# A change to a kernel

A Trainium2 kernel in raw Bass. Each change is traced through the code before it is run; then its result is given, and at the end why.

## The inputs

From the reference program:

~~~python
kernel_name = 'mk_recurrent_d2_jaxref_r8_859c8b'
~~~

The reference program's inputs, by name, type and shape:

~~~text
L0_attn_x: float32 [2, 1024, 256]
L0_attn_Wqk: float32 [256, 256]
L0_attn_bqk: float32 [256]
L0_attn_Wv: float32 [256, 256]
L0_attn_bv: float32 [256]
L0_attn_Wu: float32 [256, 256]
L0_attn_bu: float32 [256]
L0_attn_Wo: float32 [256, 256]
L0_attn_bo: float32 [256]
L0_attn_ln_g: float32 [256]
L0_attn_ln_b: float32 [256]
L0_ffn_norm_w: float32 [256]
L0_ffn_gate_w: float32 [32, 256]
L0_ffn_w13: float32 [32, 256, 256]
L0_ffn_w2: float32 [32, 128, 256]
L0_ffn_shared_gate_w: float32 [256, 128]
L0_ffn_shared_up_w: float32 [256, 128]
L0_ffn_shared_down_w: float32 [128, 256]
L1_attn_W_xproj: float32 [160, 256]
L1_attn_W_dt: float32 [256, 128]
L1_attn_b_dt: float32 [256]
L1_attn_A_log: float32 [256, 16]
L1_attn_D_param: float32 [256]
L1_ffn_sw1: float32 [341, 256]
L1_ffn_sw2: float32 [256, 341]
L1_ffn_sw3: float32 [341, 256]
L1_ffn_ew1: float32 [8, 341, 256]
L1_ffn_ew2: float32 [8, 256, 341]
L1_ffn_ew3: float32 [8, 341, 256]
L1_ffn_wr: float32 [8, 256]
~~~

## The kernel

This version passes the check below. Parts that the changes do not touch are left out, as marked.

~~~python
from contextlib import ExitStack
import concourse.bass as bass
from concourse import mybir
F32 = mybir.dt.float32
BF16 = mybir.dt.bfloat16
I32 = mybir.dt.int32
U32 = mybir.dt.uint32
ALU = mybir.AluOpType
ACT = mybir.ActivationFunctionType
AX_X = mybir.AxisListType.X
P = 128
D = 256
KD = D // P
BATCH, SEQ = 2, 1024
TOK = BATCH * SEQ
NT = TOK // P
HEAD = 16
E0, K0 = 32, 4
CAP0 = 2 * TOK * K0 // E0
I0 = 128
E1, K1 = 8, 2
H1 = D * 4 // 3
HB = -(-H1 // 3)
H1P = 3 * HB
N_STATE = 16
RANK = 128
EPS_LN = 1e-5
EPS_RMS = 1e-6
DROPPED = float(1 << 20)
def routed_tiles(experts, choices, multiple):
    n = (TOK * choices + experts * (P - 1)) // P
    return -(-n // multiple) * multiple
UNROLL = 4
# ... lines 34 to 36 left out
TILES1 = NT + R1
# ... lines 38 to 43 left out
BLOCKS_BK = [(b, k) for b in range(BATCH) for k in range(KD)]
UNITS = N_STATE * BATCH * KD
def later(t, k):
    assert isinstance(t, int) or t.min_val >= k, (t.min_val, k)
    return not isinstance(t, int) or t >= k
def pipeline(eng, n, unroll, *stages, pause=None):
    peel = 1 if min(lead for lead, _ in stages) >= 0 else 2
    def step(i, c):
        for lead, f in stages:
            if not isinstance(i, int) or 0 <= i + lead < n:
                f(i + lead, (c + lead) % unroll)
    for i in range(-max(lead for lead, _ in stages), peel * unroll):
        step(i, i)
    last = n - unroll
    cut = pause[0] // unroll if pause else peel
    for lo, hi in ((peel, cut), (cut, last // unroll)):
        if hi > lo:
            with eng.Fori(lo, hi, 1) as block:
                for c in range(unroll):
                    step(block * unroll + c, c)
        if pause and lo == peel:
            pause[1]()
    for i in range(last, n - min(lead for lead, _ in stages)):
        step(i, i)
def two_layers(nc, x, w_qvu, b_qvu, w_o, rows4, gate0, moe0, moe1, w_xproj, w_dt, per_channel, wr, out):
    rows0 = rows1 = nc.dram_tensor("rows", [TILES0 * P, D], F32, kind="Internal").ap()
    outs0 = nc.dram_tensor("outs0", [TILES0 * P, D], F32, kind="Internal").ap()
    outs1 = nc.dram_tensor("outs1", [TILES1 * P, D], F32, kind="Internal").ap()
    with ExitStack() as ctx:
        def sb(name, shape, dt=F32):
            return ctx.enter_context(nc.sbuf_tensor(name, shape, dt))
        def sem(name):
            return ctx.enter_context(nc.semaphore(name))
        class Area:
            def __init__(self, tensor, at=0):
                self.tensor, self.at = tensor, at
# ... lines 80 to 93 left out
        W = sb("W", [P, SLOTS0 * WIDTH0])
        X = sb("X", [P, NT, D])
        AR_H = sb("AR_H", [P, NT * D])
        AR_T = sb("AR_T", [P, NT * D])
        AR_U = sb("AR_U", [P, NT * D])
        R = sb("R", [P, 6144])
        H = AR_H[:, :].rearrange("p (t d) -> p t d", t=NT)
        U = AR_U[:, :].rearrange("p (t d) -> p t d", t=NT)
        XT = AR_T[:, :].rearrange("p (k n) -> p k n", k=KD)
        DELTA = AR_H[:, :].rearrange("p (k n) -> p k n", k=KD)
        DU = AR_U[:, :].rearrange("p (k n) -> p k n", k=KD)
        MB_SIZE = 1024 + 512 + 2 * H1P + 2 * 3 * P + 1024
        MB = Area(sb("MB", [P, MB_SIZE]))
        ROWS = MB.take(4, D)
        ROWS_T = MB.take(2, D)
        HID = MB.take(2, H1P)
        HID_T = MB.take(2, 3 * P)
        OUTS = MB.take(4, D)
        MC = Area(MB.tensor)
        DIAG = MC.take(2, K0 * P)
        BASE = MC.take(2, D)
# ... lines 115 to 121 left out
        CO_SIZE = 1266
        CO = Area(sb("CO", [P, CO_SIZE]))
        IDENT = CO.take(P)
        HALF = CO.take(P)
        BLOCKS = CO.take(P)
        BELOW = CO.take(P, dt=BF16)
        ONES = CO.take(P, dt=BF16)
        PICK = CO.take(2 * N_STATE, dt=BF16)
        IOTA_E = CO.take(E0)
        IOTA_P = CO.take(1)
        EXPERT = CO.take(1)
        STEPS = CO.take(NT)
        WEIGHT = CO.take(NT, K0)
        SLOT_IN = CO.take(K0, NT, dt=I32)
        SLOT_OUT = CO.take(K0, NT, dt=I32)
        W_AT = CO.take(TILES0 + 4, dt=I32)
        STAT = CO.take(4, 6)
        AGGR = CO.take(4, 2)
        MEAN_VAR = CO.take(NT, 2)
        RSTD = CO.take(NT)
        TOTAL = CO.take(NT)
        RRMS = CO.take(NT)
        A_NEG = CO.take(KD, N_STATE)
        B_DT = CO.take(KD)
        D_SKIP = CO.take(KD)
        VARS = CO.take(4)
        ROOTS = CO.take(4)
        PRODS = CO.take(4)
        EPS_COL = CO.take(1)
        assert CO.at <= CO_SIZE
        RA = Area(R)
        W_QVU = RA.take(KD, 3 * D)
        W_O = RA.take(KD, D)
        GATE0 = RA.take(KD, E0)
        B_QVU = RA.take(3 * D)
        ROW4 = RA.take(4, D)
        B_O, LN_G, LN_B, NORM_W = (ROW4[:, i, :] for i in range(4))
        TOP = RA.take(NT, 8)
        TOP_ID = RA.take(NT, 8, dt=U32)
        TOP_IDF = RA.take(NT, 8)
        SMALL = RA.take(5, E0)
        assert RA.at <= 6144
        RC = Area(R)
        GOT = RC.take(4, K0 + 1, D)
        TANH = RC.take(2, D)
        XT1_S = RC.take(2, D)
        assert RC.at <= 6144
        RS = Area(R)
        C_SB = RS.take(2, SEQ)
        DA = RS.take(2, SEQ)
        Z = RS.take(2, SEQ)
        RD = Area(R)
        DELTA_R = RD.take(TOK)
        BC = RD.take(TOK)
        assert RD.at <= 6144
        WA = Area(W, LATE0 * WIDTH0)
        Q_S = WA.take(2, D)
        V_S = WA.take(2, D)
        QT_S = WA.take(2, D)
        Z_S = WA.take(2, D)
        ZT_S = WA.take(2, D)
        KV = WA.take(BATCH * KD, P)
        assert WA.at <= SLOTS0 * WIDTH0
        MA = Area(MB.tensor)
        XT_S = MA.take(2, D)
        PRE = MA.take(2, 3 * D)
        ELU = MA.take(2, D)
        TH = MA.take(2, 2 * D)
# ... lines 190 to 192 left out
        WM = Area(W, RT0)
        STATS_X = WM.take(NT, 6)
        VARS_X = WM.take(2, NT)
        ROOTS_X = WM.take(2, NT)
        PRODS_X = WM.take(2, NT)
        WN = Area(W, LATE0 * WIDTH0)
        XN_S = WN.take(4, D)
        H_S = WN.take(4, D)
        HT_S = WN.take(4, D)
        assert WN.at <= SLOTS0 * WIDTH0
        WB = Area(W, SLOTS1 * WIDTH1)
        XN1 = WB.take(NT, D)
        W_DT = WB.take(D)
        W_XP = WB.take(KD, RANK + 96)
        WR = WB.take(KD, E1)
        BC3 = WB.take(TOK, dt=BF16)
        assert WB.at <= SLOTS0 * WIDTH0
        WC = Area(W)
        GOT1 = WC.take(NT, K1 + 1, D)
        GATED1 = WC.take(NT, D)
        TAIL = UNITS - TILES1
        SUM_LAG = 2
        PS = ctx.enter_context(nc.psum_tensor("PS", [P, 8, 512], F32))
        MIX_BANKS = ({"rows": (0, 5), "up": (1, 2), "hid": 3, "outs": (4, 6)},
                     {"rows": (0, 0), "up": (1, 1), "hid": 3, "outs": (4, 4)})
        TABLE_BANK = 7
        O_BANKS = (0, 1, 6, 7)
        SUM_BANK = 2
        Y_BANKS = (0, 5, 6, 7)
        SUM1_BANK = 1
        C_BANK, B_BANK = 5, 6
# ... lines 224 to 232 left out
            def __init__(self, n):
                self.diff, self.exps = sem(f"diff{n}"), sem(f"exps{n}")
                self.mask, self.ranks = sem(f"mask{n}"), sem(f"ranks{n}")
                self.slots, self.experts = sem(f"slots{n}"), sem(f"experts{n}")
                self.expert, self.row = sem(f"expert{n}"), sem(f"row{n}")
                self.scattered = sem(f"scattered{n}")
        r0, r1 = Routing(0), Routing(1)
# ... lines 240 to 259 left out
        m0, m1 = Mixture(0), Mixture(1)
# ... lines 261 to 279 left out
        xz_ready, dr_ready, bc3_ready = sem("xz_ready"), sem("dr_ready"), sem("bc3_ready")
        y_started = sem("y_started")
        dl_psum, dl_exp, dl_max, dl_ln, du_ready = sem("dl_psum"), sem("dl_exp"), sem("dl_max"), sem("dl_ln"), sem("du_ready")
        a_exp, a_ready, act_step = sem("a_exp"), sem("a_ready"), sem("act_step")
        c_spread, b_spread, c_copied, da_ready = sem("c_spread"), sem("b_spread"), sem("c_copied"), sem("da_ready")
# ... lines 285 to 287 left out
        def tiles_of(dram, t, n):
            return dram[bass.ds(t * P, n * P), :].rearrange("(j p) d -> p j d", p=P)
        def sums_and_y(first, on_sum, on_y):
            y = 0
            for t in range(first, NT):
                on_sum(t)
                while y <= t and y < 2 * (t - first) + 2:
                    on_y(y)
                    y += 1
            for t in range(y, NT):
                on_y(t)
        @block.sync
        def _(sp):
# ... lines 301 to 317 left out
                def load(t, c):
                    if later(t, 4):
                        sp.wait_ge(m.turned, t - 2)
                    sp.dma_start(ROWS[:, c:c + 2, :], tiles_of(rows, t, 2)).then_inc(m.loaded[c // 2], 16)
                def store(t, c):
                    sp.wait_ge(m.outs, t + 2)
                    sp.dma_start(tiles_of(outs, t, 2), OUTS[:, c:c + 2, :]).then_inc(m.stored[c // 2], 16)
# ... lines 325 to 330 left out
                def four_tiles(b):
                    store(4 * b - 4, 0)
                    load(4 * b + 4, 0)
                    store(4 * b - 2, 2)
                    load(4 * b + 6, 2)
# ... lines 336 to 342 left out
            def combine(c, outs, between):
                for i in range(4):
                    sp.dma_start(GOT[:, i, 0, :], outs[i * P:(i + 1) * P, :]).then_inc(c.shared[i], 16)
                with sp.Fori(1, NT // 4, 1) as b:
                    between(b)
                    for i in range(4):
                        sp.wait_ge(c.acc, 4 * b + (i - 3))
                        sp.dma_start(GOT[:, i, 0, :], outs[bass.ds((4 * b + i) * P, P), :]).then_inc(c.shared[i], 16)
            def load_w1(slot):
                at = bass.ds(slot * WIDTH1, WIDTH1)
                sp.dma_start(W[:, at], moe1[:, at]).then_inc(w1_loaded, 16)
            def first0():
                sp.wait_ge(h_stored, 16)
            def routed0():
                sp.wait_ge(zero_filled, 16 * R0 // 4)
                sp.wait_ge(r0.scattered, 16 * NT * K0)
                sp.wait_ge(h_stored, 16)
            def late_w0():
                sp.dma_start(W[:, LATE0 * WIDTH0:], moe0[:, LATE0 * WIDTH0:]).then_inc(w0_late, 16)
# ... lines 362 to 371 left out
            def two_w1(b):
                load_w1(2 * b - 2)
                load_w1(2 * b - 1)
# ... lines 375 to 379 left out
            def first1():
                sp.wait_ge(xn1_stored, 16)
            def routed1():
                sp.wait_ge(r1.scattered, 16 * NT * K1)
            run_mixture(m1, rows1, outs1, TILES1, first1, routed1, lambda: None)
            for i in range(2):
                sp.wait_ge(m1.stored[i], 4 * TILES1)
            sp.dma_start(GOT1[:, :, 0, :], tiles_of(outs1, 0, NT)).then_inc(c1.shared[0], 16)
            for g in range(4):
# ... lines 389 to 391 left out
        def pair(u, c):
            return (u - c) // 4 * 2 + c // 2
        def add_y(eng, half, u, c):
            if c % 2 != half:
                return
            eng.wait_ge(hc_ready, u + 1)
            if not later(u, 4):
                eng.wait_ge(y_started, c + 1)
            else:
                eng.wait_ge(y_added[half], pair(u, c))
            y = XT[:, half, (c // 2) * SEQ:(c // 2 + 1) * SEQ]
            eng.tensor_tensor(y, y, Z[:, half, :], ALU.add).then_inc(y_added[half], 1)
        @block.gpsimd
        def _(pool):
# ... lines 406 to 436 left out
            def keep_h(t, c):
                pool.wait_ge(h_ready, t + 1)
                pool.wait_ge(consts_ready, 1)
                pool.tensor_copy(H[:, bass.ds(t, 1), :], H_S[:, c:c + 1, :]).then_inc(rows_copied, 1)
            pipeline(pool, NT, 4, (0, keep_h))
            def scatter(src, rows, choices, tiles, done):
                for t in range(NT):
                    for k in range(choices):
                        pool.indirect_dma_start(
                            out=rows, out_offset=bass.IndirectOffsetOnAxis(ap=SLOT_IN[:, k, t:t + 1], axis=0),
                            in_=src[:, t, :], in_offset=None,
                            bounds_check=tiles * P - 1, oob_is_err=False).then_inc(done, 16)
# ... lines 449 to 452 left out
            def gather(c, outs, choices):
                for t in range(NT):
                    i = t % 4
                    if t >= 4:
                        pool.wait_ge(c.acc, t - 3)
                    for k in range(choices):
                        pool.indirect_dma_start(
                            out=GOT[:, i, 1 + k, :], out_offset=None, in_=outs,
                            in_offset=bass.IndirectOffsetOnAxis(ap=SLOT_OUT[:, k, t:t + 1], axis=0)).then_inc(c.got[i], 16)
            for i in range(2):
                pool.wait_ge(m0.stored[i], 4 * TILES0)
            gather(c0, outs0, K0)
            pool.wait_ge(r1.slots, 1)
            pool.wait_ge(c0.xn, NT)
            scatter(XN1, rows1, K1, TILES1, r1.scattered)
            def times_c(u, c):
                pool.wait_ge(scanned, u + 1)
                pool.wait_ge(c_copied, u + 2 - c % 2)
                pool.tensor_tensor(Z[:, c % 2, :], Z[:, c % 2, :], C_SB[:, c // 2, :], ALU.mult).then_inc(hc_ready, 1)
            pipeline(pool, TILES1, 4, (0, times_c), (0, lambda u, c: add_y(pool, 1, u, c)))
            def gather1(t):
                if t >= 4:
                    pool.wait_ge(c1.acc, t - 3)
                for k in range(K1):
                    pool.indirect_dma_start(
                        out=GOT1[:, t, 1 + k, :], out_offset=None, in_=outs1,
                        in_offset=bass.IndirectOffsetOnAxis(ap=SLOT_OUT[:, k, t:t + 1], axis=0)).then_inc(c1.got[t % 4], 16)
            for v in range(TAIL):
                times_c(TILES1 + v, (TILES1 + v) % 4)
                if v == 0:
                    for i in range(2):
                        pool.wait_ge(m1.stored[i], 4 * TILES1)
                gather1(v)
            for t in range(TAIL, NT):
                gather1(t)
        def mixture_outs(eng, m):
            bank = MIX_BANKS[m is m1]
            def copy_outs(t, c):
                eng.wait_ge(m.down, t + 1)
                if later(t, 4):
                    eng.wait_ge(m.stored[c // 2], 4 * t - 4 * c)
                src = PS[:, bank["outs"][c % 2], 0:D]
                copy = eng.tensor_copy(OUTS[:, c, :], src) if m is m0 else eng.copy(OUTS[:, c, :], src)
                copy.then_inc(m.outs, 1)
            return copy_outs
        def mixture_scalar(act, m, hidden, blocks, part):
            bank = MIX_BANKS[m is m1]
            def copy_rows_t(t, c):
                act.wait_ge(m.turned, t + 1)
                if later(t, 2):
                    act.wait_ge(m.hidden, t - 1)
                act.copy(ROWS_T[:, c % 2, :], PS[:, bank["rows"][c % 2], 0:D]).then_inc(m.rows_t, 1)
            def tanh(t, c):
                act.wait_ge(m.hidden, t + 1)
                if later(t, 2):
                    act.wait_ge(m.hid_turned, t - 1)
                act.activation(HID[:, c % 2, 0:hidden], PS[:, bank["up"][c % 2], 0:hidden], ACT.Tanh,
                               scale=0.5).then_inc(m.tanh, 1)
            def copy_hid_t(t, c):
                act.wait_ge(m.hid_turned, t + 1)
                if later(t, 2):
                    act.wait_ge(m.down, t - 1)
                act.copy(HID_T[0:part, c % 2, 0:blocks * P], PS[0:part, bank["hid"], 0:blocks * P]).then_inc(m.hid_t, 1)
            return copy_rows_t, tanh, copy_hid_t
        @block.scalar
        def _(act):
            def save_t(t, c):
                act.wait_ge(turned0, t + 1)
                if later(t, 4):
                    act.wait_ge(logits0, t - 3)
                act.copy(HT_S[:, c, :], PS[:, c, D:2 * D])
                act.copy(XT[:, :, bass.ds(t * P, P)],
                         PS[:, c, 0:D].rearrange("p (k n) -> p k n", k=KD)).then_inc(evac0, 1)
            pipeline(act, NT, 4, (0, save_t))
            def softmax(r, top, choices):
                act.wait_ge(r.diff, 1)
                act.activation(WEIGHT[:, :, 0:choices], WEIGHT[:, :, 0:choices], ACT.Exp).then_inc(r.exps, 1)
# ... lines 530 to 532 left out
            def stage_xt(t, c):
                c = c % 2
                act.wait_ge(evac0, NT)
                if later(t, 2):
                    act.wait_ge(qvu_ready, t - 1)
                act.copy(XT_S[:, c, :].rearrange("p (k n) -> p k n", k=KD),
                         XT[:, :, bass.ds(t * P, P)]).then_inc(xt_staged, 1)
            def tables(t, c):
                c = c % 2
                act.wait_ge(pre_ready, t + 1)
                if later(t, 2):
                    act.wait_ge(qv_ready, t - 1)
                act.activation(TH[:, c, :], PRE[:, c, D:3 * D], ACT.Tanh, scale=0.5)
                act.activation(ELU[:, c, :], ELU[:, c, :], ACT.Exp).then_inc(th_ready, 1)
            def save_qt(t, c):
                c = c % 2
                act.wait_ge(evac0, NT)
                act.wait_ge(q_turned, t + 1)
                act.wait_ge(xt_staged, t + 1)
                act.copy(XT[:, :, bass.ds(t * P, P)],
                         PS[:, 6 + c, 0:D].rearrange("p (k n) -> p k n", k=KD)).then_inc(qt_saved, 1)
            pipeline(act, NT, 4, (3, stage_xt), (0, save_qt), (2, tables))
            def stage_qt(t, c):
                if later(t, 2):
                    act.wait_ge(o_ready, t - 1)
                act.wait_ge(qt_saved, NT)
                act.copy(QT_S[:, c % 2, :].rearrange("p (k n) -> p k n", k=KD),
                         XT[:, :, bass.ds(t * P, P)]).then_inc(qt_staged, 1)
            def copy_zt(t, c):
                act.wait_ge(z_turned, t + 1)
                if later(t, 2):
                    act.wait_ge(wo_done, t - 1)
                act.copy(ZT_S[:, c % 2, :], PS[:, 2 + c % 2, 0:D]).then_inc(zt_ready, 1)
            def deviation(t, c):
                act.wait_ge(o_stats, t + 1)
                act.activation(STAT[:, 2 + c % 2, 2:3], STAT[:, 2 + c % 2, 1:2], ACT.Sqrt, bias=EPS_COL).then_inc(o_dev, 1)
            pipeline(act, NT, 4, (3, stage_qt), (1, deviation), (0, copy_zt))
            rows_t, tanh, hid_t = mixture_scalar(act, m0, I0, 1, P)
            pipeline(act, TILES0, UNROLL, (2, rows_t), (1, tanh), (0, hid_t))
            def tanh_acc(cm, t, c):
                act.wait_ge(cm.acc, t + 1)
                if later(t, 2):
                    act.wait_ge(cm.x, t - 1)
                act.activation(TANH[:, c % 2, :], PS[:, SUM_BANK + c, 0:D], ACT.Tanh, scale=0.5).then_inc(cm.tanh, 1)
            def diagonals(cm, m, t, i, choices, tiles):
                act.wait_ge(consts_ready, 1)
                if later(t, 2):
                    act.wait_ge(cm.acc, t - 1)
                else:
                    act.wait_ge(m.turned, tiles)
                for k in range(choices):
                    last = act.activation(DIAG[:, i, k * P:(k + 1) * P], IDENT, ACT.Copy, scale=WEIGHT[:, t, k:k + 1])
                last.then_inc(cm.diag, 1)
            def save_xt1(t, i):
                act.wait_ge(c0.turned, t + 1)
                if later(t, 2):
                    act.wait_ge(c0.logits, t - 1)
                act.copy(XT1_S[:, i, :], PS[:, i, 0:D])
                act.copy(XT[:, :, bass.ds(t * P, P)],
                         PS[:, i, 0:D].rearrange("p (k n) -> p k n", k=KD)).then_inc(c0.xt, 1)
            pipeline(act, NT, 4, (2, lambda t, c: diagonals(c0, m0, t, c % 2, K0, TILES0)),
                     (0, lambda t, c: tanh_acc(c0, t, c)), (-4, lambda t, c: save_xt1(t, c % 2)))
            act.wait_ge(small1_loaded, 96)
            act.activation(A_NEG, A_NEG, ACT.Exp).then_inc(a_exp, 1)
            for j in range(4):
                if j == 2:
                    softmax(r1, TOP1, K1)
                act.wait_ge(xz_ready, j + 1)
                act.copy(DELTA_R[:, 512 * j:512 * j + 512], PS[:, j % 2, :])
                act.copy(BC[0:96, 512 * j:512 * j + 512], PS[0:96, 2 + j % 2, :]).then_inc(dr_ready, 1)
            for n in range(8):
                k, j = n // 4, n % 4
                act.wait_ge(dl_max, n + 1)
                part = DU[:, k, 512 * j:512 * j + 512]
                act.activation(part, PS[:, j, :], ACT.Abs, bias=B_DT[:, k:k + 1]).then_inc(act_step, 1)
                act.wait_ge(act_step, n + 1)
                act.activation(part, part, ACT.Exp, scale=-1.0).then_inc(dl_exp, 1)
            act.wait_ge(dl_exp, 8)
            for b, k in BLOCKS_BK:
                part = DU[:, k, b * SEQ:(b + 1) * SEQ]
                act.activation(part, part, ACT.Ln, bias=1.0).then_inc(dl_ln, 1)
            def copy_c(u, c):
                act.wait_ge(c_spread, u + 1)
                if later(u, 4):
                    act.wait_ge(hc_ready, u - c % 2 - 2)
                h = 512 * (c % 2)
                act.copy(C_SB[:, c // 2, h:h + 512], PS[:, C_BANK, :]).then_inc(c_copied, 1)
            def decay(u, c):
                act.wait_ge(a_ready, 1)
                act.wait_ge(du_ready, c + 1)
                if later(u, 2):
                    act.wait_ge(scanned, u - 1)
                n = (u - c) // 4
                act.activation(DA[:, c % 2, :], DELTA[:, c % 2, (c // 2) * SEQ:(c // 2 + 1) * SEQ], ACT.Exp,
                               scale=A_NEG[:, c % 2, bass.ds(n, 1)]).then_inc(da_ready, 1)
                if not later(u, 4):
                    y = XT[:, c % 2, (c // 2) * SEQ:(c // 2 + 1) * SEQ]
                    act.activation(y, y, ACT.Copy, scale=D_SKIP[:, c % 2:c % 2 + 1]).then_inc(y_started, 1)
            rows_t, tanh, hid_t = mixture_scalar(act, m1, H1P, 3, HB)
            copy_outs = mixture_outs(act, m1)
            pipeline(act, TILES1, UNROLL, (2, rows_t), (1, decay), (1, tanh), (0, hid_t), (2, copy_c), (-1, copy_outs))
            def tanh1(t):
                act.wait_ge(c1.acc, t + 1)
                act.activation(GATED1[:, t, :], PS[:, SUM1_BANK + t % 4, 0:D], ACT.Tanh, scale=0.5).then_inc(c1.tanh, 1)
            diagonals(c1, m1, 0, 0, K1, TILES1)
            for v in range(NT + SUM_LAG):
                if v < TAIL:
                    copy_c(TILES1 + v, (TILES1 + v) % 4)
                    decay(TILES1 + v, (TILES1 + v) % 4)
                t = v - SUM_LAG
                if t >= 0:
                    if t + 1 < NT:
                        diagonals(c1, m1, t + 1, (t + 1) % 2, K1, TILES1)
                    tanh1(t)
        def mixture_vector(dve, m, up, scale_cols):
            bank = MIX_BANKS[m is m1]
            def gate(t, c):
                dve.wait_ge(m.tanh, t + 1)
                hid = HID[:, c % 2, 0:scale_cols]
                dve.scalar_tensor_tensor(out=hid, in0=hid, scalar=1.0, in1=PS[:, bank["up"][c % 2], 0:scale_cols],
                                         op0=ALU.add, op1=ALU.mult).then_inc(m.half, 1)
                dve.wait_ge(m.half, t + 1)
                dve.tensor_tensor(hid, hid, up(c), ALU.mult).then_inc(m.gated, 1)
            return gate
        @block.vector
        def _(dve):
            steps = [0]
            def link(ins):
                steps[0] += 1
                ins.then_inc(v_step, 1)
                dve.wait_ge(v_step, steps[0])
            def chain(sem, start):
                n = [0]
                def then(ins):
                    n[0] += 1
                    ins.then_inc(sem, 1)
                    dve.wait_ge(consts_ready, 1)
                    dve.wait_ge(sem, start + n[0])
                return then, n
            def rsqrt(then, y, v, tmp):
                then(dve.tensor_scalar(y.bitcast(I32), v.bitcast(I32), 1, None, ALU.logical_shift_right))
                then(dve.tensor_scalar(y.bitcast(I32), y.bitcast(I32), -1.0, float(0x5f3759df), ALU.mult, ALU.add))
                for _ in range(3):
                    then(dve.tensor_tensor(tmp, y, y, ALU.mult))
                    then(dve.tensor_tensor(tmp, tmp, v, ALU.mult))
                    then(dve.tensor_scalar(tmp, tmp, -0.5, 1.5, ALU.mult, ALU.add))
                    then(dve.tensor_tensor(y, y, tmp, ALU.mult))
            def move(out, src):
                return dve.tensor_scalar(out, src, 1.0, None, ALU.mult)
            for t in range(NT):
                if t % 4 == 0:
# ... lines 684 to 698 left out
            def rows_xn(t, c):
                if later(t, 4):
                    dve.wait_ge(turned0, t - 3)
                dve.tensor_scalar(XN_S[:, c, :], X[:, t, :], MEAN_VAR[:, t, 0:1], RSTD[:, bass.ds(t, 1)],
                                  ALU.subtract, ALU.mult).then_inc(xn_s_done, 1)
            def rows_h(t, c):
                if later(t, 4):
                    dve.wait_ge(rows_copied, t - 3)
                dve.wait_ge(xn_s_done, t + 1)
                dve.scalar_tensor_tensor(out=H_S[:, c, :], in0=XN_S[:, c, :], scalar=RRMS[:, bass.ds(t, 1)],
                                         in1=NORM_W, op0=ALU.mult, op1=ALU.mult).then_inc(h_ready, 1)
            pipeline(dve, NT, 4, (1, rows_xn), (0, rows_h))
            def maps(area, experts, choices):
                a = Area(*area)
                chosen = a.take(choices, NT, experts)
                slot = a.take(NT, experts)
                cut = a.take(NT, experts)
                mask = cut.rearrange("p t e -> p (t e)")[:, 0:NT * experts // 2].bitcast(BF16)
                return chosen, slot, cut, mask
# ... lines 718 to 741 left out
            def place(r, experts, choices, cap, small, area, rank, count, width):
# ... lines 743 to 791 left out
                dve.tensor_scalar(EXPERT, at, float(width), None, ALU.mult).then_inc(r.expert, 1)
            def table(r, routed):
                dve.wait_ge(r.row, 1)
                dve.tensor_copy(W_AT[0:1, 1 + NT:1 + NT + routed], PS[0:1, TABLE_BANK, 0:routed]).then_inc(r.experts, 1)
# ... lines 796 to 801 left out
            def bias_qvu(t, c):
                dve.wait_ge(qvu_ready, t + 1)
                if later(t, 2):
                    dve.wait_ge(qv_ready, t - 1)
                for lo, hi, bank in ((0, 2 * D, 0), (2 * D, 3 * D, 1)):
                    last = dve.tensor_tensor(PRE[:, c, lo:hi], PS[:, 2 * c + bank, 0:hi - lo], B_QVU[:, lo:hi], ALU.add)
                last.then_inc(pre_done, 1)
                dve.wait_ge(pre_done, t + 1)
                dve.tensor_scalar(ELU[:, c, :], PRE[:, c, 0:D], 0.0, None, ALU.min).then_inc(pre_ready, 1)
# ... lines 811 to 824 left out
            def keep_heads(b):
                dve.wait_ge(kv_added, (b + 1) * NT // BATCH)
                for k in range(KD):
                    last = dve.tensor_tensor(KV[:, b * KD + k, :], PS[:, 4 + k, 0:P], BLOCKS, ALU.mult)
                last.then_inc(kv_ready, 1)
# ... lines 830 to 833 left out
            def centre(t, c):
                dve.wait_ge(o_dev, t + 1)
                dve.reciprocal(STAT[:, 2 + c % 2, 2:3], STAT[:, 2 + c % 2, 2:3]).then_inc(z_step, 1)
                if later(t, 2):
                    dve.wait_ge(z_turned, t - 1)
                dve.scalar_tensor_tensor(out=Z_S[:, c % 2, :], in0=PS[:, O_BANKS[c], 0:D], scalar=STAT[:, 2 + c % 2, 0:1],
                                         in1=LN_G, op0=ALU.subtract, op1=ALU.mult).then_inc(z_step, 1)
            def sums_o(t, c):
                dve.wait_ge(o_ready, t + 1)
                dve.bn_stats(STAT[:, c % 2, :], PS[:, O_BANKS[c], 0:D]).then_inc(o_sums, 1)
            def scale(t, c):
                dve.wait_ge(z_step, 3 * t + 2)
                dve.scalar_tensor_tensor(out=Z_S[:, c % 2, :], in0=Z_S[:, c % 2, :], scalar=STAT[:, 2 + c % 2, 2:3],
                                         in1=LN_B, op0=ALU.mult, op1=ALU.add).then_inc(z_step, 1)
            def stats_o(t, c):
                dve.wait_ge(consts_ready, 1)
                dve.wait_ge(o_sums, t + 1)
                dve.bn_aggr(STAT[:, 2 + c % 2, 0:2], STAT[:, c % 2, :]).then_inc(o_stats, 1)
            def times_u(t, c):
                dve.wait_ge(z_step, 3 * t + 3)
                dve.scalar_tensor_tensor(out=Z_S[:, c % 2, :], in0=Z_S[:, c % 2, :], scalar=0.5, in1=U[:, t, :],
                                         op0=ALU.mult, op1=ALU.mult).then_inc(z_ready, 1)
            def make_s(t, c):
                dve.wait_ge(wo_done, t + 1)
                dve.wait_ge(z_ready, t + 1)
                dve.tensor_tensor(U[:, t, :], PS[:, 4 + c % 2, 0:D], B_O, ALU.add).then_inc(s_ready, 1)
# ... lines 860 to 866 left out
            def base0(t, c):
                if later(t, 2):
                    dve.wait_ge(c0.acc, t - 1)
                else:
                    dve.wait_ge(m0.turned, TILES0)
                    dve.wait_ge(m0.hidden, TILES0)
                dve.tensor_scalar(BASE[:, c % 2, :], X[:, t, :], MEAN_VAR[:, t, 0:1], RSTD[:, bass.ds(t, 1)],
                                  ALU.subtract, ALU.mult).then_inc(xn_again, 1)
                dve.wait_ge(c0.shared[c], 4 * t - 4 * c + 16)
                dve.wait_ge(xn_again, t + 1)
                dve.scalar_tensor_tensor(out=BASE[:, c % 2, :], in0=GOT[:, c, 0, :], scalar=0.5, in1=BASE[:, c % 2, :],
                                         op0=ALU.mult, op1=ALU.add).then_inc(c0.base, 1)
            def new_x(cm, t, c, s):
                i = c % 2
                dve.wait_ge(cm.tanh, t + 1)
                dve.scalar_tensor_tensor(out=TANH[:, i, :], in0=TANH[:, i, :], scalar=1.0, in1=PS[:, SUM_BANK + c, 0:D],
                                         op0=ALU.add, op1=ALU.mult).then_inc(gated, 1)
                dve.wait_ge(gated, t + 1)
                s(t, c).then_inc(sg_done, 1)
                dve.wait_ge(sg_done, t + 1)
                dve.scalar_tensor_tensor(out=X[:, t, :], in0=TANH[:, i, :], scalar=0.5, in1=X[:, t, :],
                                         op0=ALU.mult, op1=ALU.add).then_inc(cm.x, 1)
            xn1_made, n1, n1_sums = sem("xn1_made"), sem("n1"), sem("n1_sums")
            GROUP_STEPS = 1 + 1 + 14 + 1
            def norm1(t, i):
# ... lines 892 to 910 left out
                for j in range(4):
                    u = first + j
                    if later(u, 4):
                        dve.wait_ge(c0.turned, u - 3)
                    else:
                        dve.wait_ge(m0.down, TILES0)
                        dve.wait_ge(m0.stored[0], 4 * TILES0)
# ... lines 918 to 920 left out
                    move(XN1[:, u, :], XN1_S[:, j, :]).then_inc(c0.xn, 1)
            pipeline(dve, NT, 4, (2, base0),
                     (0, lambda t, c: new_x(c0, t, c, lambda t, c: dve.tensor_tensor(
                         TANH[:, c % 2, :], TANH[:, c % 2, :], U[:, t, :], ALU.mult))),
                     (0, norm1))
            dve.wait_ge(a_exp, 1)
            dve.tensor_scalar(A_NEG, A_NEG, -1.0, None, ALU.mult).then_inc(a_ready, 1)
            choose(r1, PS[:, 7, :], c0.logits, E1, K1, TOP1, TOP1_ID, TOP1_IDF, (MB.tensor, RT1))
            place(r1, E1, K1, TOK, SMALL1, (MB.tensor, RT1), PS[:, 6, 0:NT * E1], PS[:, 5, 0:E1], WIDTH1)
            def positive_part(n):
                k, j = n // 4, n % 4
                dve.wait_ge(dl_psum, n + 1)
                dve.tensor_scalar(DELTA[:, k, 512 * j:512 * j + 512], PS[:, j, :], B_DT[:, k:k + 1], 0.0,
                                  ALU.add, ALU.max).then_inc(dl_max, 1)
            def bc_part(q):
                parts = slice(0, 96 - 32 * q)
                if q == 0:
                    dve.wait_ge(dr_ready, 4)
                else:
                    link(dve.tensor_tensor(BC[parts, :], BC[parts, :], BC3[parts, :], ALU.subtract))
                rounded = dve.tensor_copy(BC3[parts, :], BC[parts, :])
                if q < 2:
                    link(rounded)
                else:
                    rounded.then_inc(bc3_ready, 1)
            for n in range(4):
                positive_part(n)
            bc_part(0)
            positive_part(4)
            positive_part(5)
            bc_part(1)
            positive_part(6)
            positive_part(7)
            bc_part(2)
            table(r1, R1)
            for n, (b, k) in enumerate(BLOCKS_BK):
                dve.wait_ge(dl_ln, n + 1)
                part = slice(b * SEQ, (b + 1) * SEQ)
                link(dve.tensor_tensor(DELTA[:, k, part], DELTA[:, k, part], DU[:, k, part], ALU.add))
                dve.tensor_tensor(DU[:, k, part], DELTA[:, k, part], XT[:, k, part], ALU.mult).then_inc(du_ready, 1)
            def input_b(u, c):
                dve.wait_ge(du_ready, c + 1)
                dve.wait_ge(b_spread, u + 2 - c % 2)
                if later(u, 2):
                    dve.wait_ge(y_added[c % 2], pair(u, c))
                lo = (c // 2) * SEQ
                dve.tensor_tensor(Z[:, c % 2, :].rearrange("p (a b) -> p a b", a=2),
                                  DU[:, c % 2, lo:lo + SEQ].rearrange("p (a b) -> p a b", a=2),
                                  PS[:, B_BANK:B_BANK + 2, :], ALU.mult).then_inc(bu_ready, 1)
            def scan(u, c):
                dve.wait_ge(da_ready, u + 1)
                dve.wait_ge(bu_ready, u + 1)
                dve.tensor_tensor_scan(Z[:, c % 2, :], DA[:, c % 2, :], Z[:, c % 2, :], 0.0,
                                       ALU.mult, ALU.add).then_inc(scanned, 1)
            gate = mixture_vector(dve, m1, lambda c: PS[:, 2, 0:H1P], H1P)
            pipeline(dve, TILES1, UNROLL, (-2, lambda u, c: add_y(dve, 0, u, c)), (0, input_b), (0, scan), (1, gate))
            def gate1(t):
                dve.wait_ge(c1.tanh, t + 1)
                dve.scalar_tensor_tensor(out=GATED1[:, t, :], in0=GATED1[:, t, :], scalar=1.0,
                                         in1=PS[:, SUM1_BANK + t % 4, 0:D], op0=ALU.add, op1=ALU.mult).then_inc(gated, 1)
            def x_out(t):
                dve.wait_ge(c1.y_rows, t + 1)
                dve.wait_ge(gated, NT + t + 1)
                dve.tensor_tensor(GATED1[:, t, :], GATED1[:, t, :], PS[:, Y_BANKS[t % 4], 0:D], ALU.mult).then_inc(sg_done, 1)
                dve.wait_ge(sg_done, NT + t + 1)
                dve.scalar_tensor_tensor(out=X[:, t, :], in0=GATED1[:, t, :], scalar=0.5, in1=X[:, t, :],
                                         op0=ALU.mult, op1=ALU.add).then_inc(c1.x, 1)
            for v in range(TAIL + 2):
                u = TILES1 + v
                if v >= 2:
                    add_y(dve, u % 2, u - 2, (u - 2) % 4)
                if v < TAIL:
                    input_b(u, u % 4)
                    scan(u, u % 4)
                if v > SUM_LAG:
                    gate1(v - SUM_LAG - 1)
            sums_and_y(TAIL + 2 - SUM_LAG - 1, gate1, x_out)
        def mixture_tensor(pe, m, hidden, blocks, part, width, banks):
            bank = MIX_BANKS[m is m1]
            two = 2 if m is m0 else 1
            def turn(t, c):
                pe.wait_ge(m.loaded[c // 2], 4 * t - 4 * c + 16)
                if later(t, two):
                    pe.wait_ge(m.rows_t, t + 1 - two)
                for k in range(KD):
                    last = pe.transpose(PS[:, bank["rows"][c % 2], k * P:(k + 1) * P], ROWS[:, c, k * P:(k + 1) * P], IDENT)
                last.then_inc(m.turned, 1)
            slots = SLOTS0 if m is m0 else SLOTS1
            at = {}
            def load(first, n):
                return nc.values_load_multi_w_load_instructions(
                    W_AT[0:1, bass.ds(first + 1, n)], engines=[mybir.EngineType.PE], min_val=0,
                    max_val=(slots - 1) * width, skip_runtime_bounds_check_because="VectorE keeps the table in range")[1]
            def table(t, c):
                if not isinstance(t, int) and c == 0:
                    at.clear()
                    for j, value in enumerate(load(t - 1, UNROLL + 2)):
                        at[j - 1] = value
            def offset(t, step):
                if not isinstance(t, int):
                    return at[step]
                if t not in at:
                    n = min(UNROLL, (TILES0 if m is m0 else TILES1) - t)
                    for j, value in enumerate(load(t, n)):
                        at[t + j] = value
                return at[t]
            def up(t, c):
                e = offset(t, c or UNROLL)
                pe.wait_ge(m.rows_t, t + 1)
                if m is m0:
                    if later(t, 2):
                        pe.wait_ge(m.gated, t - 1)
                    for k in range(KD):
                        last = pe.matmul(PS[:, 1 + c % 2, 0:2 * hidden], ROWS_T[:, c % 2, k * P:(k + 1) * P],
                                         W[:, bass.ds(e + 2 * k * hidden, 2 * hidden)], start=(k == 0), stop=(k == KD - 1))
                else:
                    if later(t, 1):
                        pe.wait_ge(m.gated, t)
# ... lines 1039 to 1043 left out
                last.then_inc(m.hidden, 1)
            def turn_hidden(t, c):
                pe.wait_ge(m.gated, t + 1)
                if later(t, 1):
                    pe.wait_ge(m.hid_t, t)
                for k in range(blocks):
                    last = pe.transpose(PS[0:part, bank["hid"], k * P:(k + 1) * P], HID[:, c % 2, k * part:(k + 1) * part], IDENT)
                last.then_inc(m.hid_turned, 1)
            def down(t, c):
                e = offset(t, -1 if c == UNROLL - 1 else c)
                pe.wait_ge(m.hid_t, t + 1)
                if later(t, two):
                    pe.wait_ge(m.outs, t + 1 - two)
                for k in range(blocks):
                    last = pe.matmul(PS[:, bank["outs"][c % 2], 0:D], HID_T[0:part, c % 2, k * P:(k + 1) * P],
                                     W[0:part, bass.ds(e + KD * 2 * hidden + k * D, D)],
                                     start=(k == 0), stop=(k == blocks - 1))
                last.then_inc(m.down, 1)
            return table, turn, up, turn_hidden, down
        @block.tensor
        def _(pe):
            pe.wait_ge(consts_ready, 1)
            def turn0(t, c):
                pe.wait_ge(h_ready, t + 1)
                if later(t, 4):
                    pe.wait_ge(evac0, t - 3)
                for i, rows in enumerate((XN_S, H_S)):
                    for k in range(KD):
                        last = pe.transpose(PS[:, c, i * D + k * P:i * D + (k + 1) * P],
                                            rows[:, c, k * P:(k + 1) * P], IDENT)
                last.then_inc(turned0, 1)
            def logits(t, c):
                pe.wait_ge(evac0, t + 1)
                for k in range(KD):
                    last = pe.matmul(PS[:, 7, bass.ds(t * E0, E0)], HT_S[:, c, k * P:(k + 1) * P], GATE0[:, k, :],
                                     start=(k == 0), stop=(k == KD - 1))
                last.then_inc(logits0, 1)
# ... lines 1081 to 1100 left out
            def qvu(t, c):
                pe.wait_ge(xt_staged, t + 1)
                if later(t, 2):
                    pe.wait_ge(pre_ready, t - 1)
                for lo, hi, bank in ((0, 2 * D, 0), (2 * D, 3 * D, 1)):
                    for k in range(KD):
                        last = pe.matmul(PS[:, 2 * c + bank, 0:hi - lo], XT_S[:, c, k * P:(k + 1) * P],
                                         W_QVU[:, k, lo:hi], start=(k == 0), stop=(k == KD - 1))
                last.then_inc(qvu_ready, 1)
# ... lines 1110 to 1129 left out
            def out_heads(t, c):
                pe.wait_ge(qt_staged, t + 1)
                if later(t, 4):
                    pe.wait_ge(z_ready, t - 3)
                for k in range(KD):
                    last = pe.matmul(PS[:, O_BANKS[c], k * P:(k + 1) * P], QT_S[:, c % 2, k * P:(k + 1) * P],
                                     KV[:, t // half * KD + k, :], start=True, stop=True)
                last.then_inc(o_ready, 1)
            def turn_z(t, c):
                pe.wait_ge(z_ready, t + 1)
                if later(t, 2):
                    pe.wait_ge(zt_ready, t - 1)
                for k in range(KD):
                    last = pe.transpose(PS[:, 2 + c % 2, k * P:(k + 1) * P], Z_S[:, c % 2, k * P:(k + 1) * P], IDENT)
                last.then_inc(z_turned, 1)
            def out_proj(t, c):
                pe.wait_ge(zt_ready, t + 1)
                if later(t, 2):
                    pe.wait_ge(s_ready, t - 1)
                for k in range(KD):
                    last = pe.matmul(PS[:, 4 + c % 2, 0:D], ZT_S[:, c % 2, k * P:(k + 1) * P], W_O[:, k, :],
                                     start=(k == 0), stop=(k == KD - 1))
                last.then_inc(wo_done, 1)
            pipeline(pe, NT, 4, (2, out_heads), (0, turn_z), (-1, out_proj))
            def table_row(r, routed):
                pe.wait_ge(r.expert, 1)
                pe.matmul(PS[0:1, TABLE_BANK, 0:routed], EXPERT, IDENT[:, 0:routed], start=True, stop=True).then_inc(r.row, 1)
            pe.wait_ge(w0_loaded, 16)
            pe.wait_ge(s_ready, NT)
            table_row(r0, R0)
            table, turn, up, turn_hidden, down = mixture_tensor(pe, m0, I0, 1, P, WIDTH0, 2)
            def all_experts():
                pe.wait_ge(w0_late, 32)
                pe.wait_ge(r0.experts, 1)
            pipeline(pe, TILES0, UNROLL, (0, table), (2, turn), (1, up), (0, turn_hidden), (-1, down),
                     pause=(NT - UNROLL, all_experts))
            pe.wait_ge(small1_loaded, 96)
            pe.wait_ge(m0.outs, TILES0)
            def sum_rows(cm, t, c, choices):
# ... lines 1169 to 1175 left out
                for k in range(choices):
                    terms.append((DIAG[:, i, k * P:(k + 1) * P], GOT[:, c, 1 + k, :]))
                for n, (weights, rows) in enumerate(terms):
                    last = pe.matmul(PS[:, SUM_BANK + c, 0:D], weights, rows, start=(n == 0), stop=(n == len(terms) - 1))
                last.then_inc(cm.acc, 1)
            def turn1(t, c):
                pe.wait_ge(c0.xn, t + 1)
                if later(t, 2):
                    pe.wait_ge(c0.xt, t - 1)
                for k in range(KD):
                    last = pe.transpose(PS[:, c % 2, k * P:(k + 1) * P], XN1_S[:, c, k * P:(k + 1) * P], IDENT)
                last.then_inc(c0.turned, 1)
            def logits1(t, c):
                pe.wait_ge(c0.xt, t + 1)
                for k in range(KD):
                    last = pe.matmul(PS[:, 7, bass.ds(t * E1, E1)], XT1_S[:, c % 2, k * P:(k + 1) * P], WR[:, k, :],
                                     start=(k == 0), stop=(k == KD - 1))
                last.then_inc(c0.logits, 1)
            pipeline(pe, NT, 4, (0, lambda t, c: sum_rows(c0, t, c, K0)), (-4, turn1), (-5, logits1))
            for j in range(4):
                if j == 2:
                    ranks(r1, (MB.tensor, RT1), E1, K1, PS[:, 6, 0:NT * E1], PS[:, 5, 0:E1])
                if j >= 2:
                    pe.wait_ge(dr_ready, j - 1)
                for lo, hi, bank in ((0, RANK, j % 2), (RANK, RANK + 96, 2 + j % 2)):
                    for k in range(KD):
                        last = pe.matmul(PS[0:hi - lo, bank, :], W_XP[:, k, lo:hi], XT[:, k, 512 * j:512 * j + 512],
                                         start=(k == 0), stop=(k == KD - 1))
                last.then_inc(xz_ready, 1)
            def low_rank(n):
                k, j = n // 4, n % 4
                if n >= 4:
                    pe.wait_ge(act_step, n - 3)
                pe.matmul(PS[:, j, :], W_DT[:, k * P:(k + 1) * P], DELTA_R[:, 512 * j:512 * j + 512],
                          start=True, stop=True).then_inc(dl_psum, 1)
            pe.wait_ge(dr_ready, 4)
            for n in range(8):
                low_rank(n)
            table_row(r1, R1)
            pe.wait_ge(bc3_ready, 1)
            pe.wait_ge(dl_exp, 8)
            pe.wait_ge(dl_max, 8)
            pe.wait_ge(w1_loaded, 16 * SLOTS1)
            def spread(row, part, bank):
                return pe.matmul(PS[:, bank, :], PICK[0:96, bass.ds(row, 1)].broadcast_to([96, P]),
                                 BC3[0:96, part:part + 512], start=True, stop=True)
            def spread_b(u, c):
                if c % 2:
                    return
                if later(u, 2):
                    pe.wait_ge(bu_ready, u)
                for h in range(2):
                    last = spread((u - c) // 4, (c // 2) * SEQ + 512 * h, B_BANK + h)
                last.then_inc(b_spread, 2)
            def spread_c(u, c):
                if later(u, 1):
                    pe.wait_ge(c_copied, u)
                spread((u - c) // 4 + N_STATE, c * 512, C_BANK).then_inc(c_spread, 1)
            table, turn, up, turn_hidden, down = mixture_tensor(pe, m1, H1P, 3, HB, WIDTH1, 1)
            pe.wait_ge(r1.experts, 1)
            pipeline(pe, TILES1, UNROLL, (0, table), (2, turn), (1, up), (1, spread_b), (0, turn_hidden), (2, spread_c),
                     (-1, down))
            def sum1(t):
                if t == 0:
                    pe.wait_ge(c1.shared[0], 16)
                    pe.wait_ge(m1.outs, TILES1)
                pe.wait_ge(c1.diag, t + 1)
                pe.wait_ge(c1.got[t % 4], 16 * K1 * (t // 4 + 1))
                if t >= 4:
                    pe.wait_ge(gated, NT + t - 3)
                bank = PS[:, SUM1_BANK + t % 4, 0:D]
                pe.matmul(bank, HALF, GOT1[:, t, 0, :], start=True, stop=False)
                for k in range(K1):
                    last = pe.matmul(bank, DIAG[:, t % 2, k * P:(k + 1) * P], GOT1[:, t, 1 + k, :], start=False,
                                     stop=(k == K1 - 1))
                last.then_inc(c1.acc, 1)
            def turn_y(t):
                if t == 0:
                    for half in range(KD):
                        pe.wait_ge(y_added[half], UNITS // KD)
                if t >= 4:
                    pe.wait_ge(c1.x, t - 3)
                for k in range(KD):
                    last = pe.transpose(PS[:, Y_BANKS[t % 4], k * P:(k + 1) * P], XT[:, k, t * P:(t + 1) * P], IDENT)
                last.then_inc(c1.y_rows, 1)
            for v in range(TAIL):
                spread_b(TILES1 + v, (TILES1 + v) % 4)
                spread_c(TILES1 + v, (TILES1 + v) % 4)
                if v >= SUM_LAG:
                    sum1(v - SUM_LAG)
            sums_and_y(TAIL - SUM_LAG, sum1, turn_y)
def kernel(**inputs):
# ... lines 1268 to 1271 left out
    def blocks(w):
        return w.reshape(-1, P, w.shape[1]).transpose(1, 0, 2)
    def expert0(w13, w2):
        return np.concatenate([blocks(w13).reshape(P, -1), blocks(w2).reshape(P, -1)], axis=1)
    def expert1(w1, w3, w2):
        z = np.zeros((P, KD, 2, H1P), np.float32)
        z[:, :, 0, :H1] = blocks(w1.T)
        z[:, :, 1, :H1] = blocks(w3.T)
        d = np.zeros((H1P, D), np.float32)
        d[:H1] = w2.T
        e = np.zeros((P, 3, D), np.float32)
        e[:HB] = d.reshape(3, HB, D).transpose(1, 0, 2)
        return np.concatenate([z.reshape(P, -1), e.reshape(P, -1)], axis=1)
    shared0 = expert0(np.concatenate([g["L0_ffn_shared_gate_w"], g["L0_ffn_shared_up_w"]], axis=1),
                      g["L0_ffn_shared_down_w"])
# ... lines 1287 to 1292 left out
    def halves(v):
        return v.reshape(KD, P, -1).transpose(1, 0, 2).reshape(P, -1)
# ... lines 1295 to 1311 left out
    args = [nc.dram_tensor(k, a.shape, mybir.dt.from_np(a.dtype), kind="ExternalInput").ap() for k, a in arrays.items()]
    out = nc.dram_tensor("out_dram", (P, NT, D), F32, kind="ExternalOutput").ap()
# ... lines 1314 to 1317 left out
~~~

## The check

Each version is built for the chip and then run in the instruction-level simulator with its race detector on. The run must end, and the outputs must be finite and agree with the reference within bounds. A version can fail by a data race, a semaphore race, a deadlock, NaN or inf, wrong values, a read of memory that it has not written, or a refusal by the build. The simulator fills memory that was never written with NaN and refuses most reads of bytes that still belong to an earlier tile.

## Change 1, to the kernel above

~~~diff
--- before.py
+++ after.py
@@ -607,6 +607,9 @@
                 act.activation(part, PS[:, j, :], ACT.Abs, bias=B_DT[:, k:k + 1]).then_inc(act_step, 1)
                 act.wait_ge(act_step, n + 1)
                 act.activation(part, part, ACT.Exp, scale=-1.0).then_inc(dl_exp, 1)
+            rows_t, tanh, hid_t = mixture_scalar(act, m1, H1P, 3, HB)
+            for t in range(2):
+                rows_t(t, t)
             act.wait_ge(dl_exp, 8)
             for b, k in BLOCKS_BK:
                 part = DU[:, k, b * SEQ:(b + 1) * SEQ]
@@ -628,9 +631,12 @@
                 if not later(u, 4):
                     y = XT[:, c % 2, (c // 2) * SEQ:(c // 2 + 1) * SEQ]
                     act.activation(y, y, ACT.Copy, scale=D_SKIP[:, c % 2:c % 2 + 1]).then_inc(y_started, 1)
-            rows_t, tanh, hid_t = mixture_scalar(act, m1, H1P, 3, HB)
+            def more_rows_t(t, c):
+                if later(t, 2):
+                    rows_t(t, c)
             copy_outs = mixture_outs(act, m1)
-            pipeline(act, TILES1, UNROLL, (2, rows_t), (1, decay), (1, tanh), (0, hid_t), (2, copy_c), (-1, copy_outs))
+            pipeline(act, TILES1, UNROLL, (2, more_rows_t), (1, decay), (1, tanh), (0, hid_t), (1, copy_c),
+                     (-1, copy_outs))
             def tanh1(t):
                 act.wait_ge(c1.acc, t + 1)
                 act.activation(GATED1[:, t, :], PS[:, SUM1_BANK + t % 4, 0:D], ACT.Tanh, scale=0.5).then_inc(c1.tanh, 1)
@@ -953,9 +959,11 @@
             positive_part(7)
             bc_part(2)
             table(r1, R1)
-            for n, (b, k) in enumerate(BLOCKS_BK):
-                dve.wait_ge(dl_ln, n + 1)
-                part = slice(b * SEQ, (b + 1) * SEQ)
+            def delta_u(u, c):
+                if later(u, 4):
+                    return
+                dve.wait_ge(dl_ln, c + 1)
+                k, part = c % 2, slice(c // 2 * SEQ, (c // 2 + 1) * SEQ)
                 link(dve.tensor_tensor(DELTA[:, k, part], DELTA[:, k, part], DU[:, k, part], ALU.add))
                 dve.tensor_tensor(DU[:, k, part], DELTA[:, k, part], XT[:, k, part], ALU.mult).then_inc(du_ready, 1)
             def input_b(u, c):
@@ -973,7 +981,8 @@
                 dve.tensor_tensor_scan(Z[:, c % 2, :], DA[:, c % 2, :], Z[:, c % 2, :], 0.0,
                                        ALU.mult, ALU.add).then_inc(scanned, 1)
             gate = mixture_vector(dve, m1, lambda c: PS[:, 2, 0:H1P], H1P)
-            pipeline(dve, TILES1, UNROLL, (-2, lambda u, c: add_y(dve, 0, u, c)), (0, input_b), (0, scan), (1, gate))
+            pipeline(dve, TILES1, UNROLL, (1, delta_u), (-2, lambda u, c: add_y(dve, 0, u, c)), (0, input_b), (0, scan),
+                     (1, gate))
             def gate1(t):
                 dve.wait_ge(c1.tanh, t + 1)
                 dve.scalar_tensor_tensor(out=GATED1[:, t, :], in0=GATED1[:, t, :], scalar=1.0,
@@ -1013,6 +1022,8 @@
                     max_val=(slots - 1) * width, skip_runtime_bounds_check_because="VectorE keeps the table in range")[1]
             def table(t, c):
                 if not isinstance(t, int) and c == 0:
+                    if m is m1:
+                        pe.wait_ge(r1.experts, 1)
                     at.clear()
                     for j, value in enumerate(load(t - 1, UNROLL + 2)):
                         at[j - 1] = value
@@ -1212,7 +1223,6 @@
             for n in range(8):
                 low_rank(n)
             table_row(r1, R1)
-            pe.wait_ge(bc3_ready, 1)
             pe.wait_ge(dl_exp, 8)
             pe.wait_ge(dl_max, 8)
             pe.wait_ge(w1_loaded, 16 * SLOTS1)
@@ -1224,6 +1234,8 @@
                     return
                 if later(u, 2):
                     pe.wait_ge(bu_ready, u)
+                else:
+                    pe.wait_ge(bc3_ready, 1)
                 for h in range(2):
                     last = spread((u - c) // 4, (c // 2) * SEQ + 512 * h, B_BANK + h)
                 last.then_inc(b_spread, 2)
@@ -1232,8 +1244,7 @@
                     pe.wait_ge(c_copied, u)
                 spread((u - c) // 4 + N_STATE, c * 512, C_BANK).then_inc(c_spread, 1)
             table, turn, up, turn_hidden, down = mixture_tensor(pe, m1, H1P, 3, HB, WIDTH1, 1)
-            pe.wait_ge(r1.experts, 1)
-            pipeline(pe, TILES1, UNROLL, (0, table), (2, turn), (1, up), (1, spread_b), (0, turn_hidden), (2, spread_c),
+            pipeline(pe, TILES1, UNROLL, (0, table), (2, turn), (1, up), (1, spread_b), (0, turn_hidden), (1, spread_c),
                      (-1, down))
             def sum1(t):
                 if t == 0:
~~~

### Trace

1. The diff, in order.
 - ACT: `rows_t(0)` and `rows_t(1)` of `m1` move ahead of `act.wait_ge(dl_exp, 8)`. They touch bank 0, ROWS_T, `m1.turned` and `m1.rows_t`.
 - ACT pipeline: `more_rows_t` skips tiles 0 and 1; `copy_c` goes from lead 2 to lead 1 (bank 5, C_SB).
 - DVE: the DELTA/DU loop becomes the stage `delta_u`, lead 1 (`dl_ln`, `v_step`, `du_ready`).
 - DVE pipeline: `delta_u` is added first in the list.
 - PE `table`: gains `pe.wait_ge(r1.experts, 1)` in the rolled loop for `m1`.
 - PE: the `bc3_ready` wait leaves the straight code and goes into `spread_b` for u < 2.
 - PE: the `r1.experts` wait before the pipeline is removed; `spread_c` goes from lead 2 to lead 1.

2. Early `rows_t`: can ACT and PE block each other? `rows_t(0)` waits `m1.turned >= 1`. PE reaches `turn(0)` after `dl_exp` 8, `dl_max` 8 and `w1_loaded`. The 8 `dl_exp` increments are issued on ACT before `rows_t(0)`, and `dl_max` comes from DVE, which has no need of `rows_t`. `turn(1)` waits `rows_t >= 1` and stands before `up(0)` in step i=-1, so `rows_t(1)` (turned 2) is fed. The loads come through `run_mixture`, partly left out; `first1` waits `xn1_stored`, which nothing printed ties to the moved ACT code. No cycle appears.
 Bank 0 held `low_rank` results. Both readers, the Abs step (through `dl_exp`) and `positive_part` (`dl_max`), are waited for by PE before `turn(0)`. That closes bank 0, and also banks 1 and 2 for `up(0)`.

3. `delta_u`: does every tile get its block in time? Prologue on DVE: i=-1 gives u=0, i=0 gives u=1, i=1 gives u=2, i=2 gives u=3; later trips return. For c=0..3, `k = c % 2` and part `c // 2` reproduce (0,0),(0,1),(1,0),(1,1), the order of BLOCKS_BK and of the `dl_ln` increments. `input_b(u)` and `decay(u)` wait `du_ready >= c + 1`.
 `decay` then overwrites XT for y in place. The DU product that reads the same XT block carries the matching `du_ready` increment, so `act.wait_ge(du_ready, c + 1)` orders it.

4. Does the new interleaving deadlock? Step i=-1: PE does `turn(1)`, `up(0)`, `spread_b(0)`, `spread_c(0)`; ACT does `decay(0)` (needs `du_ready` 1, DVE at i=-1), `tanh(0)` (hidden 1), `copy_c(0)` (c_spread 1); DVE does `delta_u(0)`, then `gate(0)` (tanh 1). Step i=0: PE `up(1)` needs gated 1, present; ACT `decay(1)` needs `du_ready` 2, from `delta_u(1)`, first on DVE at i=0; `spread_c(1)` needs c_copied 1, present.
 Step i=3: `copy_c(4)` waits `hc_ready >= 2`, needing `scan(1)`, DVE at i=1, and c_copied 2 for u=1. `spread_b(4)` waits `bu_ready >= 4`, that is `input_b(3)` at DVE i=3, which needs b_spread 4 from `spread_b(2)` at PE i=1; the preceding `gate(3)` sits at DVE i=2 and needs `tanh(3)`, ACT i=2. In a middle trip the same distances recur. At the end, TAIL continues from u = TILES1, and lead 1 still covers every u below TILES1. No cycle.

5. Does PE read W_AT before the table exists? `offset` on integer tiles loads without a wait. The minimum lead is -1, so peel is 2 and the prologue runs to i=7. `up` reaches tile 8, and the loads are 0..3, 4..7, 8..11. With NT = 2048/128 = 16 these are W_AT columns 1..12. The layer-1 table copy writes columns `1 + NT` = 17 onward. The first rolled trip, t=8, now waits for `r1.experts` before `load(7, 6)`. So the W_AT bytes are covered; the writer of columns 1..16 lies in left-out lines, and the old `m0` pause at tile 12 uses the same split.

6. The removed wait guarded more than W_AT. What else did `r1.experts` order? `table_row(r1, R1)` has PE write `PS[0:1, TABLE_BANK, 0:routed]` with `TABLE_BANK = 7`. DVE's `table(r1, R1)` waits `r.row` and reads that same row with `dve.tensor_copy(W_AT[...], PS[0:1, TABLE_BANK, 0:routed]).then_inc(r.experts, 1)`.
 `spread_b` writes `B_BANK + h` with `C_BANK, B_BANK = 5, 6`: h=0 is bank 6, h=1 is bank 7, all 128 partitions, 512 columns. So `spread_b(0)` overwrites the table row.

7. Is `spread_b(0)` still ordered after the DVE read? PE's waits after `table_row` and before it are `dl_exp` 8, `dl_max` 8, `w1_loaded`, `m1.loaded`, `m1.rows_t` 1 and `bc3_ready` 1. On DVE the order is `positive_part(7)`, `bc_part(2)` (which increments `bc3_ready`), then `table(r1, R1)`. `bc3_ready` therefore fires on the instruction just before the table copy, and its value 1 says nothing of that copy. `dl_max` 8 is earlier still. `rows_t` comes from ACT, which has not waited on anything after the table copy: `rows_t(0)` waits only `turned`. `w1_loaded` is incremented by SP weight loads whose printed part does not involve `r1.experts`.
 The earliest PE wait that covers the copy is either `c_copied`/`gated` chains through `decay(0)` (`du_ready`, after the table copy on DVE) or the rolled loop's own wait. Both come after `spread_b(0)` at i=-1.

8. Consequence. PE, released by `bc3_ready`, issues the bank 6 and bank 7 matmuls while DVE starts the copy from bank 7. The PSUM page of the Trainium skill says TensorE writing and VectorE reading one bank and quadrant at once is a collision the hardware does not arbitrate. It is both an unordered write after read on the same bytes and a same-bank conflict. In an unlucky order W_AT would also receive B values in place of weight offsets, but the missing order itself exists on every schedule.

9. Remaining places. On PE, BC3 is read first by `spread_b(0)` behind its new wait, and `spread_c(0)` follows it on PE in the same step, so BC3 is complete. Bank 5 for `spread_c(0)` was last read by `place`, which precedes `bc_part` on DVE; `bc3_ready` covers that. Bank 6 from ranks is covered likewise. ROWS_T against the routing area at RT1 depends on left-out lines; `place` precedes all of `dl_max` on DVE.

10. Weighing: the other moves hold. The unordered bank-7 pair, `spread_b(0)` with h=1 against the layer-1 `table` copy, is expected to be reported first, as a data race, before any wrong offsets could show.

Verdict before the run: it fails with a data race (chance of passing: 6 in 100).

### Result

The version failed with a data race.

~~~text
PsumBankConflict: PSUM bank conflict (core 0): PE WRITE(PS) and the earlier DVE READ(PS) both use PSUM bank 7, partitions 0-31, and nothing orders them: the earlier instruction is DVE instruction #1003 and engine PE is only synchronized with DVE instructions through #1002.
Prior Instruction I-4337 : DVE TensorCopy wait:S[row1]>=1 out=[dt.int32@CO_set+787:[[1266, 1], [1, 40]]] in=[dt.float32@PS_set+3584:[[4096, 1], [1, 40]]]  update:S[experts1]++1
Current Instruction I-6440 :  PE Matmult out=[dt.float32@PS_set+3584:[[4096, 128], [1, 512]]] in=[dt.bfloat16@W_set+48592:[[50688, 96], [1, 512]], dt.bfloat16@CO_set+1024:[[2532, 96], [0, 128]]] start_tensor_calc=True stop_tensor_calc=True tile_size=(128, 128) tile_position=(0, 0)  update:S[b_spread]+=2
~~~

## Trying a fix

Steps 6 and 7 found this fault. PE I-6440 is `spread_b(0)` with h=1 on bank 7; DVE I-4337, #1003, is the `table` copy that increments `experts1`. `bc3_ready` covers only #1002. `spread_b(0)` must also wait for `r1.experts`, leaving `up(0)` early.

~~~diff
--- before.py
+++ after.py
@@ -1237,4 +1237,5 @@
                 else:
                     pe.wait_ge(bc3_ready, 1)
+                    pe.wait_ge(r1.experts, 1)
                 for h in range(2):
                     last = spread((u - c) // 4, (c // 2) * SEQ + 512 * h, B_BANK + h)
~~~

The copy itself increments `r1.experts`, so bank 7 is read before either matmul of `spread_b(0)`, and `spread_c(0)` follows on PE. The copy needs only `r.row`, issued earlier on PE, and precedes the DVE pipeline, so no cycle arises. The remaining risk is a second unordered pair behind the early `up(0)` or the moved `copy_c`, likely only in left-out areas. The counted distances hold, so a pass is expected. Chance of passing: 87 in 100.

The patched version passed the check.

The pass confirms that the wait cures the race while `turn(1)` and `up(0)` stay ahead of it. The h=0 matmul on bank 6 waits too, though it does not need the copy. The forecast's "needs only `r.row`" is too narrow: on DVE the copy also follows `dl_psum` 8 and `dr_ready` 4, both fed before `spread_b(0)`. Its remark on left-out areas was a guess. The pass settles nothing about the chip.

## Why change 1 failed

Before the change, `pe.wait_ge(r1.experts, 1)` ahead of the `m1` pipeline protected bank 7 as well as the offsets. The deciding rule is in the message and the PSUM page of the Trainium skill: TensorE writing and VectorE reading one bank and quadrant must be ordered. By that page, if the two accesses overlap in time, a chip raises a collision error and the read may return wrong data, here weight offsets. Whether the two would overlap in time on a chip is not run.

The trace in hindsight. The verdict was right. Steps 6 and 7 decided it, and #1002 against #1003 bears them out.

The doubt in step 5 about W_AT columns 1 to 12 and the one in step 9 about ROWS_T against the area at RT1 rested on left-out lines. The patched version still loads columns 1 to 4 in `up(0)` before any `r1.experts` wait, while the loads of columns 5 to 12 now come after the wait in `spread_b(0)`. It leaves the ROWS_T order as it was, and it passes the simulator. The interleaving of steps 2 to 4 runs to the end there.

The `r1.experts` wait in the rolled loop's `table` stays in the patched version, but the wait in `spread_b(0)` already comes before it. The overwritten offsets named in step 8 would come from the same missing order, which the patched version supplies.

To carry over. When a semaphore wait is moved later or narrowed to the consumer of the copied table, list also the PSUM bank that the copy reads, and check that the next TensorE write to that bank still waits for the copy itself rather than for the instruction before it.
